# A change to a kernel

A Trainium2 kernel in raw Bass. Each change is traced through the code before it is run; then its result is given, and at the end why.

## The inputs

From the reference program:

~~~python
kernel_name = 'mk_sandwich_d2_jaxref_r4_0d4db4'
~~~

The reference program's inputs, by name, type and shape:

~~~text
L0_attn_x: float32 [2, 2048, 256]
L0_attn_rms1_w: float32 [256]
L0_attn_rms2_w: float32 [256]
L0_attn_W_in: float32 [1024, 256]
L0_attn_conv_w: float32 [512, 1, 4]
L0_attn_conv_b: float32 [512]
L0_attn_W_xproj: float32 [96, 512]
L0_attn_W_dt: float32 [512, 64]
L0_attn_b_dt: float32 [512]
L0_attn_A_log: float32 [512, 16]
L0_attn_D_skip: float32 [512]
L0_attn_W_out: float32 [256, 512]
L0_attn_W_router: float32 [8, 256]
L0_attn_gate_w: float32 [8, 512, 256]
L0_attn_up_w: float32 [8, 512, 256]
L0_attn_down_w: float32 [8, 256, 512]
L0_ffn_W_r: float32 [256, 256]
L0_ffn_W_k: float32 [256, 256]
L0_ffn_W_v: float32 [256, 256]
L0_ffn_mu_r: float32 [256]
L0_ffn_mu_k: float32 [256]
L1_attn_w_qkv: float32 [768, 256]
L1_attn_b_qkv: float32 [768]
L1_attn_w_o: float32 [256, 256]
L1_attn_b_o: float32 [256]
L1_ffn_ln1_weight: float32 [256]
L1_ffn_ln1_bias: float32 [256]
L1_ffn_ln2_weight: float32 [256]
L1_ffn_ln2_bias: float32 [256]
L1_ffn_qkv_weight: float32 [384, 256]
L1_ffn_proj_weight: float32 [256, 256]
L1_ffn_router_weight: float32 [8, 256]
L1_ffn_moe_w1: float32 [8, 256, 512]
L1_ffn_moe_w2: float32 [8, 512, 256]
~~~

## The kernel

This version passes the check below. Parts that the changes do not touch are left out, as marked.

~~~python
import concourse.bass as bass
from concourse import mybir
from contextlib import ExitStack
fp32 = mybir.dt.float32
bf16 = mybir.dt.bfloat16
i32 = mybir.dt.int32
u32 = mybir.dt.uint32
ALU = mybir.AluOpType
ACT = mybir.ActivationFunctionType
AX = mybir.AxisListType
P = 128
D = 256
# ... lines 13 to 16 left out
ED = 512
EC = ED // P
NS = 16
# ... lines 20 to 23 left out
NB = L // T
# ... lines 25 to 32 left out
def lin(unit, per, off):
    a, b, i = unit
    return per * b + off if i is None else i * (per * a) + (per * b + off)
class Link:
    def __init__(self, eng, sem, base=0, pad=None):
        self.eng, self.sem, self.n, self.base, self.pad = eng, sem, 0, base, pad
# ... lines 39 to 54 left out
    def sem(self, name):
        s = self.nc.alloc_semaphore(name=f"{self.tag}_{name}")
        self.sems.append(s)
        return s
# ... lines 59 to 91 left out
            pool.affine_select(out=per.ident[:], in_=per.ident[:], compare_op=ALU.not_equal, fill=1.0,
                               base=0, pattern=[[-1, P]], channel_multiplier=1).then_inc(s, 1)
            pool.memset(per.MU[:], 0.0).then_inc(s, 1)
            pool.memset(per.zero2[:], 0.0).then_inc(s, 1)
            pool.wait_ge(s, 4)
def mamba_phase(nc, io, per):
    H, LG, R2, ident = per.H, per.LG, per.R2, per.ident
    NBUF = 4
    with ExitStack() as ctx:
        m = Mem(nc, ctx, "a", per.sems)
        w_z = m.sb("w_z", [P, DC, ED])
        w_x = m.sb("w_x", [P, KC, DC, ED])
        w_proj = m.sb("w_proj", [P, EC, R + 2 * NS])
        w_dt = m.sb("w_dt", [R, ED])
        w_out = m.sb("w_out", [P, EC, D])
        w_router = m.sb("w_router", [P, DC, E])
        rms1 = m.sb("rms1", [P, DC])
        conv_b = m.sb("conv_b", [P, EC])
        b_dt = m.sb("b_dt", [P, EC])
        d_skip = m.sb("d_skip", [P, EC])
        a_log = m.sb("a_log", [P, EC, NS])
        a_neg = m.sb("a_neg", [P, EC, NS])
        diag_d = m.sb("diag_d", [P, EC, P])
        halfneg = m.sb("halfneg", [P, TJ, 2])
        xl = m.sb("xl", [P, TJ, D])
        mv = m.sb("mv", [P, TJ, 2])
        st = m.sb("st", [P, TJ, 6])
        pad = m.sb("pad", [P, 8])
        pv = m.sb("pv", [P, TJ, 2])
        neg = m.sb("neg", [P, TJ])
        pw = m.sb("pw", [P, TJ, 2])
        nb = m.sb("nb", [P, TJ, 2])
        st2 = m.sb("st2", [P, TJ, 6])
        mv2 = m.sb("mv2", [P, TJ, 2])
        ms = m.sb("ms", [P, TJ])
        eps_rms = m.sb("eps_rms", [P, TJ])
        shared = m.sb("shared", [P, DC * T])
        hn = shared[:].rearrange("p (a d) -> p a d", d=D)
        x1 = hn
        dbc = m.sb("dbc", [R + 2 * NS, T])
        hT = m.sb("hT", [P, DC, KC - 1 + T])
        halo = [m.sb(f"halo{s}", [P, DC, KC - 1]) for s in range(2)]
        xc = [m.sb(f"xc{s}", [P, EC, T]) for s in range(2)]
        z = [m.sb(f"z{s}", [P, EC, T]) for s in range(2)]
        delta = [m.sb(f"delta{s}", [P, EC, T]) for s in range(2)]
        u = [m.sb(f"u{s}", [P, EC, T]) for s in range(2)]
        b_bc = m.sb("b_bc", [P, NBUF, T])
        c_tok = [m.sb(f"c_tok{s}", [P, TJ, NS]) for s in range(2)]
        hs = [m.sb(f"hs{k}", [P, EC, T]) for k in range(NBUF)]
        carry = m.sb("carry", [P, 2, EC, NS])
        acc = [m.sb(f"acc{s}", [P, TJ, ED]) for s in range(2)]
# ... lines 143 to 149 stand in the diff
        hT_ps = [m.ps(f"h_ps{k}", [P, ED]) for k in range(2)]
        fx = m.ps("fx", [P, T])
        fy = m.ps("fy", [P, T])
        s_w = m.sem("weights")
        s_wm = m.sem("conv_weights")
        s_wx = m.sem("tap_weights")
        s_x = m.sem("x_loaded")
        s_rows = m.sem("rows_normed")
        s_rst = m.sem("rows_stored")
        s_const = m.sem("constants")
        s_prep = m.sem("prepared")
        s_mv = m.sem("moments")
        s_pv = m.sem("variance")
        s_rt = m.sem("rstd")
        s_pw = m.sem("shift")
        s_mv2 = m.sem("moments2")
        s_ms = m.sem("meansq")
        s_rr = m.sem("rms")
        s_hn = m.sem("hn")
        s_xn = m.sem("layer_norm")
        s_halo = m.sem("halo")
        s_full = {"X": m.sem("x_task_full"), "Y": m.sem("y_task_full")}
        s_free = {"X": m.sem("x_task_free"), "Y": m.sem("y_task_free")}
        s_zc = m.sem("z_silu")
        s_xc = m.sem("xc")
        s_bst = m.sem("b_rows_stored")
        s_bl = [m.sem(f"b_loaded{k}") for k in range(NBUF)]
        s_sp = m.sem("softplus_parts")
        s_q = m.sem("softplus_rounded")
        s_fix = m.sem("softplus_fix")
        s_sub = m.sem("softplus_fixed")
        s_ln = m.sem("ln")
        s_delta = m.sem("delta")
        s_u = m.sem("u")
        s_da = m.sem("dA")
        s_dbx = m.sem("dBx")
        s_scan = m.sem("scan")
# ... lines 187 to 193 stand in the diff
        s_x1 = m.sem("x1")
        s_yl = m.sem("last_y")
        s_yg = m.sem("last_y_gated")
        s_h1 = m.sem("x1_copied")
        s_d = m.sem("dve_chain")
        s_a = m.sem("act_chain")
        s_p = m.sem("pool_chain")
        EARLY = {1: ["y0"], 2: ["y3"], 3: ["f0", "f1"], 4: ["xc0.2"], 5: ["xc1.1"], 6: ["xc2.0"], 7: ["xc2.3"], 8: ["xc3.2"],
                 11: ["d2", "d3"], 12: ["z1"], 13: ["g0"]}
        LATE = {1: ["y1", "y2"], 2: ["o0"], 3: ["xc0.0", "xc0.1"], 4: ["xc0.3", "xc1.0"], 5: ["xc1.2", "xc1.3"],
                6: ["xc2.1", "xc2.2"], 7: ["xc3.0", "xc3.1"], 8: ["xc3.3", "o1"], 9: ["dt"], 10: ["d0", "d1"],
                11: ["ct", "z0"], 12: ["z2"], 13: ["g1", "z3"], 14: ["r"]}
        MID_ACT = {3: ["f0", "f1"], 6: ["xc1"], 7: ["xc2"], 10: ["dt"], 11: ["d2", "d3", "exp"], 12: ["z0", "z1"],
                   13: ["z2", "g0"], 14: ["z3"]}
        END_ACT = {4: ["xc0"], 8: ["silus"], 9: ["x1"], 10: ["d0", "d1"], 11: ["round", "ct"], 12: ["ln"], 13: ["g1"]}
        ON_X = ("y1", "y3", "f0", "xc0", "xc2", "o1", "d0", "d2", "ct", "z1", "z3", "g0")
        FRONT = ["f0", "f1", "xc0", "xc1", "xc2", "xc3", "dt", "d0", "d1", "d2", "d3", "ct", "z0", "z1", "z2", "z3"]
        def side(name):
            return "X" if name.split(".")[0] in ON_X else "Y"
        def first_parts(names, b):
            return [t.split(".")[0] for t in names if side(t) == b and ("." not in t or t.endswith(".0"))]
        SEQ = {b: [t for n in range(NS) for t in first_parts(EARLY.get(n, []) + LATE.get(n, []), b)] for b in "XY"}
# ... lines 216 to 223 stand in the diff
            if U is None:
                return FSEQ[b].index(name) + 1
            return lin(U, len(SEQ[b]), len(FSEQ[b]) + SEQ[b].index(name) + 1)
        def h2T_of(s):
            return acc[s][:, 0:DC, :]
        def loaded(U, n):
            return lin(U, 16 * (NS // NBUF), 16 * (n // NBUF + 1))
        def turned(U, n, j):
            return lin(U, NS * TJ, TJ * n + j + 1 + TURNED)
        def summed_count(U, n, j):
# ... lines 234 to 241 stand in the diff
        def slot(n, c):
            return SLOT[(n * EC + c) % (NS * EC)]
        def last_scan(n, c):
            g = n * EC + c - 1
            while SLOT[g % (NS * EC)] != slot(n, c):
                g -= 1
            return g
        def piled(U, n, j):
            return lin(U, NS * NPL, NPL * (n + 1) + PILED.index(j) + 1)
        ROWS = R + 2 * NS
        N_WEIGHTS = 16 * 11
        N_PREP = 1 + EC + 9
        PER_D = 2 * (2 + 2)
        SCANNED, TURNED, KEPT = EC, 8, 2 * NS
        def unit(i, hf):
            return (2, hf, i)
        def after(U):
            return (U[0], U[1] + 1, U[2])
        def before(U):
            return (U[0], U[1] - 1, U[2])
        block = ctx.enter_context(nc.Block())
        @block.sync
        def _(sp):
            xv = io["L0_attn_x"].rearrange("b (j p) d -> p (b j) d", p=P)
            sp.dma_start(xl[:], xv[:, 0:TJ, :]).then_inc(s_x, 16)
            sp.dma_start(w_m, io["w_in"][:, :, 0:ED]).then_inc(s_wm, 16)
            sp.dma_start(taps[:], io["conv_w"]).then_inc(s_wm, 16)
            for t, n in ((rms1, "rms1"), (conv_b, "conv_b"), (w_proj, "w_proj0"), (w_dt, "w_dt"), (b_dt, "b_dt"),
                         (a_log, "a_log"), (d_skip, "d_skip"), (w_out, "w_out"), (per.rms2, "rms2"), (w_router, "w_router0")):
                sp.dma_start(t[:], io[n]).then_inc(s_w, 16)
            sp.dma_start(w_z[:], io["w_in"][:, :, ED:]).then_inc(s_w, 16)
            rv = io["norm_rows"].rearrange("(t p) d -> p t d", p=P)
            sp.sem_inc(s_rst, 16)
            def store_b(s, q):
                rows = slice(q * NS // 2, (q + 1) * NS // 2)
                sp.dma_start(io["b_rows"][s, rows, :], dbc[R + q * NS // 2:R + (q + 1) * NS // 2, :]).then_inc(s_bst, 16)
            def load_b(n, s):
                sp.dma_start(b_bc[:, n % NBUF, :], io["b_rows"][s, n:n + 1, :].broadcast_to([P, T])).then_inc(s_bl[n % NBUF], 16)
            sp.wait_ge(s_free["Y"], FSEQ["Y"].index("dt") + 1)
            for q in range(2):
                store_b(0, q)
            sp.wait_ge(s_bst, 32)
            for n in range(NBUF):
                load_b(n, 0)
            with sp.Fori(0, NB) as i:
                for hf in range(2):
                    U = unit(i, hf)
                    F = after(U)
                    for n in range(NS):
                        if n == 1:
                            t0 = i * TJ + (BT if hf == 0 else TJ)
                            sp.wait_ge(s_xn, lin(U, 1, 1))
                            sp.dma_start(xl[:], xv[:, bass.ds(t0, TJ), :]).then_inc(s_x, 16)
                        if n == NS - NBUF:
                            sp.wait_ge(s_free["Y"], count("dt", U))
                            store_b(1 - hf, 0)
                        if n == NS - 1:
                            tile0 = i * TJ + (BT - TJ if hf == 0 else 0)
                            sp.wait_ge(s_rows, lin(U, 1, 1))
                            sp.dma_start(rv[:, bass.ds(tile0, TJ), :], hn).then_inc(s_rst, 16)
                        sp.wait_ge(s_dbx, lin(U, 2 * NS, 2 * n + 2))
                        if n == NS - NBUF:
                            store_b(1 - hf, 1)
                            sp.wait_ge(s_bst, lin(F, 32, 32))
                        load_b((n + NBUF) % NS, hf if n + NBUF < NS else 1 - hf)
            for k in range(NBUF):
                sp.wait_ge(s_bl[k], 16 * (2 * NB * (NS // NBUF) + 1))
            sp.wait_ge(s_rows, 2 * NB + 1)
            sp.dma_start(rv[:, TILES - TJ:, :], hn).then_inc(s_rst, 16)
            sp.wait_ge(s_rst, 16 * (2 * NB + 2))
        @block.gpsimd
        def _(pool):
            pool.memset(halfneg[:], -0.5).then_inc(s_const, 1)
            pool.memset(eps_rms[:], EPS_RMS).then_inc(s_const, 1)
            pool.memset(z[1][:], 0.0).then_inc(s_prep, 1)
            pool.memset(acc[1][:], 0.0).then_inc(s_prep, 1)
# ... lines 318 to 324 stand in the diff
                pool.tensor_tensor(pw[:], pv[:], halfneg[:], ALU.pow).then_inc(s_rt, 1)
                pool.wait_ge(s_rt, lin(F, 1, 1))
                pool.tensor_tensor(nb[:], pw[:], neg[:].unsqueeze(2).broadcast_to([P, TJ, 2]), ALU.mult).then_inc(s_pw, 1)
            def front_u(F, s, q):
                half = slice(2 * q, 2 * q + 2)
                pool.wait_ge(s_delta, lin(F, 2, q + 1))
                pool.tensor_tensor(u[s][:, half, :], delta[s][:, half, :], xc[s][:, half, :], ALU.mult).then_inc(s_u, 1)
            def rms(tile0, nth):
                pool.wait_ge(s_mv2, nth(1))
                pool.tensor_tensor(ms[:], mv2[:, :, 0], mv2[:, :, 0], ALU.mult).then_inc(s_ms, 1)
                pool.wait_ge(s_ms, nth(3) + -2)
                pool.tensor_tensor(ms[:], ms[:], eps_rms[:], ALU.add).then_inc(s_ms, 1)
                pool.wait_ge(s_ms, nth(3) + -1)
                pool.tensor_tensor(ms[:], ms[:], mv2[:, :, 1], ALU.add).then_inc(s_ms, 1)
                pool.wait_ge(s_ms, nth(3))
                pool.tensor_tensor(R2[:, bass.ds(tile0, TJ)], ms[:], halfneg[:, :, 0], ALU.pow).then_inc(s_rr, 1)
            def product(U, n, q, s):
# ... lines 342 to 356 stand in the diff
            for q in range(2):
                front_u(F0, 0, q)
                if q == 0:
                    pool.wait_ge(s_bl[0], 16)
                pool.wait_ge(s_u, q + 1)
                product(F0, 0, q, 0)
            with pool.Fori(0, NB) as i:
                for hf in range(2):
                    U = unit(i, hf)
                    F = after(U)
                    tile0 = i * TJ + (BT - TJ if hf == 0 else 0)
                    for n in range(NS):
                        if n == 2:
                            front_power(F)
                        if n == NS - 1:
                            pool.wait_ge(s_u, lin(F, 2, 2))
                        pool.wait_ge(s_turn, lin(U, NS * TJ, TJ * (n - 1) + TURNED))
                        pool.wait_ge(s_carry, lin(U, NS, n - 1 + KEPT))
# ... lines 375 to 381 stand in the diff
                            pool.wait_ge(s_xc, lin(F, 1, 1))
                            pool.wait_ge(s_free[side("xc3")], count("xc3", U))
# ... lines 384 to 390 stand in the diff
            link = Link(act, s_a)
            def moments(F):
                act.wait_ge(s_mv, lin(F, 1, 1))
                act.activation(neg[:], mv[:, :, 0], ACT.Copy, scale=-1.0)
                act.activation(pv[:, :, 0], mv[:, :, 1], ACT.Copy, bias=EPS_LN)
                act.activation(pv[:, :, 1], mv[:, :, 1], ACT.Copy, scale=1.0 + EPS_RMS, bias=EPS_LN * EPS_RMS).then_inc(s_pv, 1)
            def norms(F):
                act.wait_ge(s_pw, lin(F, 1, 1))
                for j in range(TJ):
                    last = act.activation(hn[:, j, :], xl[:, j, :], ACT.Identity, scale=pw[:, j, 1:2], bias=nb[:, j, 1:2])
                last.then_inc(s_hn, 1)
            def layer_norms(U, tile0):
                act.wait_ge(s_pw, lin(U, 1, 1))
                for j in range(TJ):
                    last = act.activation(H[:, bass.ds(tile0 + j, 1), :].rearrange("p a d -> p (a d)"), xl[:, j, :],
                                          ACT.Identity, scale=pw[:, j, 0:1], bias=nb[:, j, 0:1])
                last.then_inc(s_xn, 1)
            def evac(name, U, F, s, silu=False):
                b = side(name)
                ps = fx if b == "X" else fy
                done = s_free[b]
                act.wait_ge(s_full[b], count(name, U))
                k = int(name[-1]) if name[-1].isdigit() else 0
                if name in ("f0", "f1"):
                    act.activation(hT[:, k, KC - 1:], ps[:], ACT.Copy, scale=rms1[:, k:k + 1]).then_inc(done, 1)
                    if name == "f1":
                        act.wait_ge(s_free["X"], count("f0", U))
                        act.wait_ge(s_free["Y"], count("f1", U))
                        act.activation(hT[:, :, 0:KC - 1], halo[s][:], ACT.Copy).then_inc(s_halo, 1)
                        act.wait_ge(s_halo, lin(F, 2, 1))
                        act.activation(halo[s][:], hT[:, :, T:], ACT.Copy).then_inc(s_halo, 1)
                elif name[:2] == "xc":
                    if silu:
                        act.activation(xc[s][:, k, :], ps[:], ACT.Silu, bias=conv_b[:, k:k + 1]).then_inc(done, 1)
                    else:
                        act.activation(xc[s][:, k, :], ps[:], ACT.Copy).then_inc(done, 1)
                elif name[0] == "z":
                    act.activation(z[s][:, k, :], ps[:], ACT.Copy).then_inc(done, 1)
                elif name == "dt":
                    if U is not None:
                        act.wait_ge(s_bst, lin(U, 32, 32))
                    act.activation(dbc[:], ps[0:R + 2 * NS, :], ACT.Copy).then_inc(done, 1)
                elif name[0] == "d":
                    act.activation(u[s][:, k, :], ps[:], ACT.Abs, bias=b_dt[:, k:k + 1]).then_inc(s_sp, 1)
                    act.activation(delta[s][:, k, :], ps[:], ACT.Relu, bias=b_dt[:, k:k + 1]).then_inc(done, 1)
                elif name == "ct":
                    act.activation(c_tok[s][:], ps[:, 0:TJ * ROWS].rearrange("p (a n) -> p a n", n=ROWS)[:, :, R + NS:],
                                   ACT.Copy).then_inc(done, 1)
                elif name in ("g0", "g1"):
                    act.activation(h2T_of(s)[:, k, :], ps[:], ACT.Copy, scale=per.rms2[:, k:k + 1]).then_inc(done, 1)
            def copy_x1(tile0):
                for j in range(TJ):
                    last = act.activation(x1[:, j, :], H[:, bass.ds(tile0 + j, 1), :].rearrange("p a d -> p (a d)"), ACT.Copy)
                last.then_inc(s_h1, 1)
            def norm_rows(tile0):
                for j in range(TJ):
                    last = act.activation(hn[:, j, :], H[:, bass.ds(tile0 + j, 1), :].rearrange("p a d -> p (a d)"), ACT.Copy,
                                          scale=R2[:, bass.ds(tile0 + j, 1)])
                last.then_inc(s_rows, 1)
            def silus(U, F, s):
                for name in ("z2", "z3"):
                    act.wait_ge(s_free[side(name)], count(name, before(U)))
                act.activation(z[1 - s][:], z[1 - s][:], ACT.Silu).then_inc(s_zc, 1)
                for c in range(EC - 1):
                    act.wait_ge(s_free[side(f"xc{c}")], count(f"xc{c}", U))
                    last = act.activation(xc[s][:, c, :], xc[s][:, c, :], ACT.Silu, bias=conv_b[:, c:c + 1])
                last.then_inc(s_xc, 1)
                evac("xc3", U, F, s, silu=True)
            def softplus_exp(F, s):
                act.wait_ge(s_sp, lin(F, EC + 1, EC))
                act.activation(u[s][:], u[s][:], ACT.Exp, scale=-1.0).then_inc(s_sp, 1)
            def softplus_round(F, s):
                act.wait_ge(s_sp, lin(F, EC + 1, EC + 1))
                act.activation(acc[s][:].rearrange("p a b -> p (a b)"), u[s][:].rearrange("p a b -> p (a b)"), ACT.Copy,
                               bias=1.0).then_inc(s_q, 1)
            def softplus_ln(F, s):
                act.wait_ge(s_fix, lin(F, 2, 2))
                act.activation(u[s][:], u[s][:], ACT.Ln, bias=1.0).then_inc(s_ln, 1)
            def factor(U, n, c, s):
                k = n % NS
                act.wait_ge(s_scan, lin(U, NS * EC, last_scan(n, c) + 1 + SCANNED))
                act.activation(dA[slot(n, c)][:], delta[s][:, c, :], ACT.Exp, scale=a_neg[:, c, k:k + 1]).then_inc(s_da, 1)
            def copy_sums(U, s):
                for k, j in enumerate(PILED):
                    act.wait_ge(s_sum, piled(U, 0, j))
                    act.activation(acc[s][:, j, :], sum_ps[k][:], ACT.Copy).then_inc(s_sumc, 1)
            def weighted(U, n, j, s):
                if j not in OFF:
                    return
                act.wait_ge(s_turn, turned(U, n, j))
# ... lines 481 to 494 stand in the diff
            norms(F0)
            act.wait_ge(s_w, N_WEIGHTS)
            act.wait_ge(s_prep, N_PREP - 1 - EC)
            act.sem_inc(s_zc, 1)
            act.sem_inc(s_part, NO)
            for name in FRONT:
                if name == "xc0":
                    link(act.activation(a_neg[:], a_log[:], ACT.Exp))
                    act.activation(a_neg[:], a_neg[:], ACT.Copy, scale=-1.0).then_inc(s_prep, 1)
                    for c in range(EC):
                        act.activation(diag_d[:, c, :], ident[:], ACT.Copy, scale=d_skip[:, c:c + 1]).then_inc(s_prep, 1)
                if name == "ct":
                    softplus_exp(F0, 0)
                    softplus_round(F0, 0)
                if name == "z0":
                    softplus_ln(F0, 0)
                    for c in range(RING):
                        act.wait_ge(s_delta, c // 2 + 1)
                        act.activation(dA[slot(0, c)][:], delta[0][:, c, :], ACT.Exp, scale=a_neg[:, c, 0:1]).then_inc(s_da, 1)
                evac(name, None, F0, 0, silu=True)
                if name == "xc3":
                    for b in "XY":
                        act.wait_ge(s_free[b], max(FSEQ[b].index(t) for t in ("xc2", "xc3") if t in FSEQ[b]) + 1)
                    act.sem_inc(s_xc, 1)
            for b in "XY":
                act.wait_ge(s_free[b], len(FSEQ[b]))
            with act.Fori(0, NB) as i:
                for hf in range(2):
                    U = unit(i, hf)
                    F = after(U)
                    tile0 = i * TJ + (BT - TJ if hf == 0 else 0)
                    def task(name):
                        if name == "exp":
                            softplus_exp(F, 1 - hf)
                        elif name == "round":
                            softplus_round(F, 1 - hf)
                        elif name == "ln":
                            softplus_ln(F, 1 - hf)
                        elif name == "x1":
                            copy_x1(tile0)
                        elif name == "silus":
                            silus(U, F, 1 - hf)
                        else:
                            evac(name, U, F, 1 - hf)
                    for n in range(NS):
                        here = hf if n else 1 - hf
# ... lines 541 to 558 stand in the diff
                        if n == 2:
# ... lines 560 to 566 stand in the diff
                            norms(F)
                        if n == 14:
                            norm_rows(tile0)
                        for name in END_ACT.get(n, []):
                            task(name)
            end = (0, 2 * NB, None)
            for j in OFF:
                weighted(end, 0, j, 1)
            copy_sums(end, 1)
            act.wait_ge(s_free["Y"], len(FSEQ["Y"]) + 2 * NB * len(SEQ["Y"]) + 2)
            act.wait_ge(s_rst, 16 * (2 * NB + 1))
            copy_x1(TILES - TJ)
            for name in ("g0", "g1"):
                k = int(name[-1])
                act.wait_ge(s_full["Y"], len(FSEQ["Y"]) + 2 * NB * len(SEQ["Y"]) + 3 + k)
                act.activation(h2T_of(1)[:, k, :], fy[:], ACT.Copy, scale=per.rms2[:, k:k + 1]).then_inc(s_free["Y"], 1)
            act.wait_ge(s_rr, 2 * NB + 1)
            norm_rows(TILES - TJ)
        @block.vector
        def _(dve):
            dve.memset(hs[NBUF - 1][:], 0.0).then_inc(s_prep, 1)
            link = Link(dve, s_d, 0, pad)
            def stats(F):
                dve.wait_ge(s_x, lin(F, 16, 16))
                for j in range(TJ):
                    last = dve.bn_stats(st[:, j, :], xl[:, j, :])
                link(last, padded=True)
                for j in range(TJ):
                    last = dve.bn_aggr(mv[:, j, :], st[:, j, :])
                last.then_inc(s_mv, 1)
            def flat(t, q):
                return t[:].rearrange("p a b -> p (a b)")[:, q * 2 * T:(q + 1) * 2 * T]
            def softplus_fix(F, s):
                dve.wait_ge(s_q, lin(F, 1, 1))
                for q in range(2):
                    dve.scalar_tensor_tensor(out=flat(acc[s], q), in0=flat(acc[s], q), scalar=-1.0, in1=flat(u[s], q),
                                             op0=ALU.add, op1=ALU.subtract).then_inc(s_fix, 1)
            def softplus_sub(F, s):
                for q in range(2):
                    dve.wait_ge(s_fix, lin(F, 2, q + 1))
                    dve.tensor_tensor(flat(delta[s], q), flat(delta[s], q), flat(acc[s], q), ALU.subtract).then_inc(s_sub, 1)
            def softplus_add(F, s):
                dve.wait_ge(s_ln, lin(F, 1, 1))
                for q in range(2):
                    dve.wait_ge(s_sub, lin(F, 2, q + 1))
                    dve.tensor_tensor(flat(delta[s], q), flat(delta[s], q), flat(u[s], q), ALU.add).then_inc(s_delta, 1)
            def gated(U, c, s):
                b = side(f"y{c}")
                dve.wait_ge(s_full[b], count(f"y{c}", U))
                if c == 0:
                    dve.wait_ge(s_zc, lin(U, 1, 1))
# ... lines 618 to 634 left out
            def summed(U, n, j, s):
                if j not in ON:
# ... lines 637 to 640 left out
                if k == 0:
                    if j == 0:
                        dve.wait_ge(s_free[side("ct")], count("ct", before(U)))
                    dve.tensor_scalar(acc[s][:, j, :], hT_ps[j % 2][:], weight, None, ALU.mult).then_inc(s_acc, 1)
                    return
                dve.wait_ge(s_acc, lin(U, NS * ND, ND * (n - 1) + ON.index(j) + 1 + ND))
                dve.scalar_tensor_tensor(out=acc[s][:, j, :], in0=hT_ps[j % 2][:], scalar=weight,
                                         in1=acc[s][:, j, :], op0=ALU.mult, op1=ALU.add).then_inc(s_acc, 1)
# ... lines 649 to 658 left out
            dve.sem_inc(s_scan, SCANNED)
            dve.sem_inc(s_acc, ND)
# ... lines 661 to 719 left out
            end = (0, 2 * NB, None)
            for j in ON:
                summed(end, 0, j, 1)
# ... lines 723 to 737 left out
        def _(pe):
            pe.sem_inc(s_turn, TURNED)
            def output(ps, c, s):
                pe.matmul(ps[:], diag_d[:, c, :], xc[s][:, c, :], start=True, stop=False)
                for j in range(TJ):
                    last = pe.matmul(ps[:, j * P:(j + 1) * P], acc[s][:, j, c * P:(c + 1) * P], ident[:],
                                     start=False, stop=j == TJ - 1)
                return last
            def run(name, U, F, s, ps, part_=None):
                k = int(name[-1]) if name[-1].isdigit() else 0
                if name in ("f0", "f1"):
                    pe.wait_ge(s_hn, lin(F, 1, 1))
                    for j in range(TJ):
                        last = pe.transpose(ps[:, j * P:(j + 1) * P], hn[:, j, k * P:(k + 1) * P], ident[:])
                elif name[:2] == "xc":
                    for q in range(KC) if part_ is None else (part_,):
                        for d in range(DC):
                            last = pe.matmul(ps[:], w_x[:, q, d, k * P:(k + 1) * P], hT[:, d, q:q + T],
                                             start=q == 0 and d == 0, stop=q == KC - 1 and d == DC - 1)
                elif name[0] == "z":
                    for d in range(DC):
                        last = pe.matmul(ps[:], w_z[:, d, k * P:(k + 1) * P], hT[:, d, KC - 1:], start=d == 0, stop=d == DC - 1)
                elif name == "dt":
                    pe.wait_ge(s_xc, lin(F, 1, 1))
                    for c in range(EC):
                        last = pe.matmul(ps[0:R + 2 * NS, :], w_proj[:, c, :], xc[s][:, c, :], start=c == 0, stop=c == EC - 1)
                elif name == "ct":
                    for j in range(TJ):
                        last = pe.transpose(ps[:, j * ROWS:(j + 1) * ROWS], dbc[:, j * P:(j + 1) * P], ident[0:ROWS, 0:ROWS])
                elif name[0] == "d":
                    last = pe.matmul(ps[:], w_dt[:, k * P:(k + 1) * P], dbc[0:R, :], start=True, stop=True)
                elif name[0] == "y":
                    last = output(ps, k, s)
                elif name in ("o0", "o1"):
                    for j in range(2):
                        for c in range(EC):
                            last = pe.matmul(ps[:, j * D:(j + 1) * D], z[s][:, c, (2 * k + j) * P:(2 * k + j + 1) * P],
                                             w_out[:, c, :], start=c == 0, stop=c == EC - 1)
                elif name in ("g0", "g1"):
                    for j in range(TJ):
                        last = pe.transpose(ps[:, j * P:(j + 1) * P], x1[:, j, k * P:(k + 1) * P], ident[:])
                elif name == "r":
                    for j in range(TJ):
                        for d in range(DC):
                            last = pe.matmul(ps[:, j * E:(j + 1) * E], h2T_of(s)[:, d, j * P:(j + 1) * P],
                                             w_router[:, d, :], start=d == 0, stop=d == DC - 1)
                return last
            def task(name, U, F, s):
                whole, _, part_ = name.partition(".")
                b = side(name)
                if part_ in ("", "0"):
                    if not (U is None and count(whole, U) == 1):
                        pe.wait_ge(s_free[b], count(whole, U) + -1)
                    if whole == "xc0":
                        pe.wait_ge(s_halo, lin(F, 2, 2))
                    if whole in ("d0", "ct"):
# ... lines 794 to 800 stand in the diff
                    if whole == "g0":
                        pe.wait_ge(s_h1, lin(U, 1, 1))
                    if whole == "r":
                        pe.wait_ge(s_free["X"], count("g0", U))
                last = run(whole, U, F, s, fx if b == "X" else fy, int(part_) if part_ else None)
                if part_ in ("", str(KC - 1)):
                    last.then_inc(s_full[b], 1)
            def turn(U, n, j):
                q, m_ = (j - 2, n) if j >= 2 else (j + 2, n - 1)
                if q in ON:
                    pe.wait_ge(s_acc, lin(U, NS * ND, ND * m_ + ON.index(q) + 1 + ND))
                else:
                    pe.wait_ge(s_part, lin(U, NS * NO, NO * m_ + OFF.index(q) + 1 + NO))
                if j == 0:
                    pe.wait_ge(s_scan, lin(U, NS * EC, n * EC + SCANNED))
                for c in range(EC):
                    last = pe.transpose(hT_ps[j % 2][:, c * P:(c + 1) * P], hs[(n - 1) % NBUF][:, c, j * P:(j + 1) * P], ident[:])
                last.then_inc(s_turn, 1)
            def pile(U, n, j):
                pe.wait_ge(s_part, part_count(U, n, j))
                if n == 1:
                    pe.wait_ge(s_sumc, lin(U, NPL, PILED.index(j) + 1))
                pe.matmul(sum_ps[PILED.index(j)][:], ident[:], part[:, j // 2, :], start=n == 1, stop=n == 0).then_inc(s_sum, 1)
            F0 = (0, 0, None)
            pe.wait_ge(s_w, N_WEIGHTS)
            pe.wait_ge(s_wx, 1)
            for name in FRONT:
                task(name, None, F0, 0)
# ... lines 829 to 834 stand in the diff
                    F = after(U)
                    for n in range(NS):
                        turn(U, n, 0)
                        turn(U, n, 1)
                        if n != 1:
                            pile(U, n - 1, 3)
                        for name in EARLY.get(n, []):
# ... lines 842 to 847 stand in the diff
                            task(name, U, F, 1 - hf)
            end = (0, 2 * NB, None)
            for j in range(TJ):
# ... lines 851 to 859 stand in the diff
                output(last_y[c], c, 1).then_inc(s_yl, 1)
            pe.wait_ge(s_yg, EC)
            y_end = len(FSEQ["Y"]) + 2 * NB * len(SEQ["Y"])
            for q, name in enumerate(("o0", "o1", "g0", "g1", "r")):
                pe.wait_ge(s_free["Y"], y_end + q)
                if name == "g0":
                    pe.wait_ge(s_h1, 2 * NB + 1)
                run(name, None, F0, 1, fy).then_inc(s_full["Y"], 1)
def routing_phase(nc, io, per, tag, load_weights):
    LG = per.LG
    G = TILES * E
    CH = 4
    PT = PAIRS // CH
    with ExitStack() as ctx:
        m = Mem(nc, ctx, tag, per.sems)
        mx = m.sb("mx", [P, TILES])
        prob = m.sb("prob", [P, TILES, E])
        rsum = m.sb("rsum", [P, TILES])
        v8 = m.sb("v8", [P, TILES, 8])
        i8 = m.sb("i8", [P, TILES, 8], u32)
        idx = m.sb("idx", [P, TILES, 2])
        lane = m.sb("lane", [P, E])
        one_hot = [m.sb(f"one_hot{k}", [P, TILES, E]) for k in range(2)]
        picks = m.sb("picks", [P, TILES, E], bf16)
        before = m.sb("before", [P, P], bf16)
        ones = m.sb("ones", [P, P], bf16)
        onesf = m.sb("onesf", [P, TILES])
        upto = m.sb("upto", [P, E, TILES])
        pos = m.sb("pos", [P, TILES, E])
        cnt = m.sb("cnt", [P, E])
        cnt_i = m.sb("cnt_i", [P, E], i32)
        tiles_f = m.sb("tiles_f", [P, E])
        cum = m.sb("cum", [P, E])
        base = m.sb("base", [P, E])
        hit = m.sb("hit", [P, TILES, E])
        slot_f = m.sb("slot_f", [P, PAIRS])
        slot_i = m.sb("slot_i", [P, 2, PAIRS], i32)
        col = m.sb("col", [P, PAIRS], bf16)
        row = m.sb("row", [P, PAIRS], bf16)
        lanes = m.sb("lanes", [P, P], bf16)
        number = m.sb("number", [P, PAIRS], bf16)
        part = m.sb("part", [P, 1])
        in_row = m.sb("in_row", [P, PAIRS, P], bf16)
        in_col = m.sb("in_col", [P, PAIRS, NP], bf16)
        marks = m.sb("marks", [P, PAIRS, 2, NP], bf16)
        who = m.sb("who", [P, NP])
        none = m.sb("none", [P, NP])
        whose = m.sb("whose", [P, NP])
        step_i = m.sb("step_i", [1, NP])
        plan_f = m.sb("plan_f", [1, NP])
        rank_ps = m.ps("rank", [P, G])
# ... lines 911 to 929 left out
        def _(pool):
# ... lines 931 to 937 left out
            pool.iota(part[:], pattern=[[0, 1]], base=0, channel_multiplier=1, allow_small_or_imprecise_dtypes=True).then_inc(s_c, 1)
# ... lines 939 to 943 left out
        def _(act):
# ... lines 945 to 947 left out
            for q in range(CH):
                t = slice(q * PT, (q + 1) * PT)
                act.wait_ge(s_col, q + 1)
                act.activation(marks[:, t, 0, :], in_col[:, t, :], ACT.Copy, scale=part[:, 0:1]).then_inc(s_lane, 1)
# ... lines 952 to 1242 left out
    def add(self, dve, link, U, s, t0, old=None):
        x = self.x
        dve.wait_ge(self.s_sc, lin(U, 1, 1))
        dve.tensor_tensor(x[:, bass.ds(t0, TJ), :], x[:, bass.ds(t0, TJ), :] if old is None else old, self.r[s][:],
                          ALU.add).then_inc(self.s_x, 1)
        dve.wait_ge(self.s_x, lin(U, 1, 1))
        link.carry_wait()
        if not self.again:
            return
        for j in range(TJ):
            last = dve.bn_stats(self.st2[:, j, :], x[:, t0 + j, :])
        link(last, padded=True)
        for j in range(TJ):
            last = dve.bn_aggr(self.agg2[:, j, :], self.st2[:, j, :])
        link(last, padded=True)
        dve.tensor_copy(self.per.MV[:, bass.ds(t0, TJ), :], self.agg2[:])
        last = dve.tensor_scalar(self.v2[s][:, 0, :], self.agg2[:, :, 1], EPS_LN, None, ALU.add)
        if self.twice:
            last = dve.tensor_scalar(self.v2[s][:, 1, :], self.agg2[:, :, 1], 1.0 + EPS_LN, EPS_LN * EPS_LN, ALU.mult, ALU.add)
        last.then_inc(self.s_v2, 1)
# ... lines 1263 to 1322 left out
            def add(u):
                if x_in is not None:
                    dve.wait_ge(s_xl[u % 2], 16 * (u // 2 + 1))
                res.add(dve, link, (0, u, None), u % 2, u * TJ, xl[u % 2][:] if x_in is not None else None)
# ... lines 1327 to 1367 left out
def channel_mix_phase(nc, io, per, x):
    with ExitStack() as ctx:
# ... lines 1370 to 1437 left out
        def _(dve):
            for s in range(2):
                dve.memset(halo[s][:], 0.0).then_inc(s_halo, 1)
            dve.sem_inc(s_mix, 2)
# ... lines 1442 to 1466 left out
            def body(U, s, n):
# ... lines 1468 to 1478 left out
                elif n == 1:
# ... lines 1480 to 1521 left out
def attention_matrix_phase(nc, io, per, x):
    with ExitStack() as ctx:
# ... lines 1524 to 1604 left out
        def _(pe):
            pe.wait_ge(s_c, 5)
            pe.sem_inc(s_g, 2)
# ... lines 1608 to 1656 left out
def attend_phase(nc, io, per, x):
# ... lines 1658 to 1663 left out
    with ExitStack() as ctx:
# ... lines 1665 to 1687 left out
        part = m.sb("part", [P, 2, Q, D])
# ... lines 1689 to 1867 left out
        def _(dve):
# ... lines 1869 to 1918 left out
            for n in range(N + LATE_R):
# ... lines 1920 to 1936 left out
                if has(o):
                    dve.wait_ge(s_d, c_pr)
                    for q in range(Q):
                        hk = slice(q * NHEAD, (q + 1) * NHEAD)
                        dve.tensor_tensor(heads(part[:, 0, q, :]), group(qkv[o % 2][:, q, D + 3 * KV:]), probs(pr[:, 0, hk]), ALU.mult)
                        last = dve.tensor_tensor(heads(part[:, 1, q, :]), group(qkv[o % 2][:, q, D + KV:D + 2 * KV]), probs(pr[:, 1, hk]),
                                                 ALU.mult)
                    c_part = mark(last)
                if has(o):
                    dve.wait_ge(s_d, c_part)
                    dve.tensor_tensor(att[o % 2][:, Q:, :], part[:, 0], part[:, 1], ALU.add).then_inc(s_att, 1)
# ... lines 1948 to 2171 left out
~~~

## The check

Each version is built for the chip and then run in the instruction-level simulator with its race detector on. The run must end, and the outputs must be finite and agree with the reference within bounds. A version can fail by a data race, a semaphore race, a deadlock, NaN or inf, wrong values, a read of memory that it has not written, or a refusal by the build. The simulator fills memory that was never written with NaN and refuses most reads of bytes that still belong to an earlier tile.

## Change 1, to the kernel above

~~~diff
--- before.py
+++ after.py
@@ -143,7 +143,7 @@
         part = m.sb("part", [P, TJ // 2, ED])
         w_m = hs[0][:, 0:DC, :]
         taps = hs[1]
-        RING = 3
+        RING = 2
         dA = [m.ps(f"dA{c}", [P, T]) for c in range(RING)]
         sum_ps = [m.ps(f"sum{k}", [P, ED]) for k in range(EC - RING)]
         last_y = dA + sum_ps
@@ -187,7 +187,6 @@
         s_turn = m.sem("h_transposed")
         s_acc = m.sem("summed_by_dve")
         s_part = m.sem("weighted_by_act")
-        s_add = m.sem("summed_by_pool")
         s_sum = m.sem("summed_by_pe")
         s_sumc = m.sem("sum_copied")
         s_carry = m.sem("carry")
@@ -216,8 +215,7 @@
         FSEQ = {b: [t for t in FRONT if side(t) == b] for b in "XY"}
         OFF = (1, 3)
         ON = tuple(j for j in range(TJ) if j not in OFF)
-        ND, NO, ADDS = len(ON), len(OFF), NS - 1
-        ADDED, PILED = OFF[0], OFF[1:]
+        ND, NO, PILED = len(ON), len(OFF), OFF
         NPL = len(PILED)
         def count(name, U):
             b = side(name)
@@ -234,8 +232,6 @@
             return lin(U, NS * ND, ND * n + ON.index(j) + 1 + ND)
         def part_count(U, n, j):
             return lin(U, NS * NO, NO * n + OFF.index(j) + 1 + NO)
-        def added_count(U, n, j):
-            return lin(U, ADDS, (n - 1 if n > 1 else 0) + 2)
         SLOT = [g % RING for g in range(NS * EC)]
         if RING == 3:
             SLOT[-1] = 1
@@ -318,7 +314,6 @@
             pool.memset(xc[1][:], 0.0).then_inc(s_prep, 1)
             pool.memset(part[:], 0.0).then_inc(s_prep, 1)
             pool.memset(H[:, BT - TJ:BT, :], 0.0).then_inc(s_prep, 1)
-            pool.sem_inc(s_add, 1)
             pool.wait_ge(s_const, 2)
             def front_power(F):
                 pool.wait_ge(s_pv, lin(F, 1, 1))
@@ -342,15 +337,6 @@
                 half = slice(2 * q, 2 * q + 2)
                 pool.tensor_tensor(hs[n % NBUF][:, half, :], u[s][:, half, :],
                                    b_bc[:, n % NBUF:n % NBUF + 1, :].broadcast_to([P, 2, T]), ALU.mult).then_inc(s_dbx, 1)
-            def add(U, n, j, s):
-                if j != ADDED or n == 1:
-                    return
-                pool.wait_ge(s_part, part_count(U, n, j))
-                if n == 0:
-                    pool.wait_ge(s_add, added_count(U, 0, j) + -1)
-                elif n > 2:
-                    pool.wait_ge(s_add, added_count(U, n - 1, j))
-                pool.tensor_tensor(acc[s][:, j, :], acc[s][:, j, :], part[:, j // 2, :], ALU.add).then_inc(s_add, 1)
             F0 = (0, 0, None)
             front_power(F0)
             pool.wait_ge(s_xc, 1)
@@ -375,7 +361,6 @@
                         pool.wait_ge(s_bl[(n + 1) % NBUF], loaded(U, n + 1))
                         for q in range(2):
                             product(U, n + 1, q, hf if n + 1 < NS else 1 - hf)
-                            add(U, n, 2 * q + 1, hf if n else 1 - hf)
                         if n == 12:
                             rms(tile0, lambda per_: lin(U, per_, per_))
                         if n == NS - 3:
@@ -384,7 +369,6 @@
                             for q in range(2):
                                 front_u(F, 1 - hf, q)
             end = (0, 2 * NB, None)
-            add(end, 0, ADDED, 1)
             rms(TILES - TJ, lambda per_: per_ * (2 * NB + 1))
         @block.scalar
         def _(act):
@@ -481,14 +465,8 @@
                 k = (n - 1) % NS
                 if n == 1 and j == OFF[0]:
                     act.wait_ge(s_free[side("ct")], count("ct", before(U)))
-                if j in PILED:
-                    act.wait_ge(s_sum, piled(U, n - 1, j))
-                    to = part[:, j // 2, :]
-                elif n == 1:
-                    to = acc[s][:, j, :]
-                else:
-                    act.wait_ge(s_add, added_count(U, 0, j) + -1 if n == 0 else added_count(U, n - 1, j))
-                    to = part[:, j // 2, :]
+                act.wait_ge(s_sum, piled(U, n - 1, j))
+                to = part[:, j // 2, :]
                 act.activation(to, hT_ps[j % 2][:], ACT.Copy, scale=c_tok[s][:, j, k:k + 1]).then_inc(s_part, 1)
             F0 = (0, 0, None)
             moments(F0)
@@ -541,18 +519,18 @@
                         there = hf if n + 1 < NS else 1 - hf
                         if n == NS - 1:
                             act.wait_ge(s_delta, lin(F, 2, 2))
-                        factor(U, n, 3, hf)
+                        factor(U, n, 2, hf)
                         weighted(U, n, 1, here)
                         if n == 1:
                             copy_sums(U, 1 - hf)
-                        factor(U, n + 1, 0, there)
+                        factor(U, n, 3, hf)
                         act.activation(carry[:, here, :, (n - 1) % NS], hs[(n - 1) % NBUF][:, :, T - 1],
                                        ACT.Copy).then_inc(s_carry, 1)
                         if n == 0:
                             layer_norms(U, i * TJ + BT * hf)
                         for name in MID_ACT.get(n, []):
                             task(name)
-                        factor(U, n + 1, 1, there)
+                        factor(U, n + 1, 0, there)
                         weighted(U, n, 3, here)
                         if n == 9:
                             act.wait_ge(s_free[side("o1")], count("o1", U))
@@ -560,7 +538,7 @@
                             act.wait_ge(s_rst, lin(U, 16, 16))
                         if n == 14:
                             act.wait_ge(s_rr, lin(U, 1, 1))
-                        factor(U, n + 1, 2, there)
+                        factor(U, n + 1, 1, there)
                         if n == 1:
                             moments(F)
                         if n == 2:
@@ -794,7 +772,6 @@
                         pe.wait_ge(s_free[side("dt")], count("dt", U))
                     if whole == "y0":
                         pe.wait_ge(s_acc, lin(U, NS * ND, 2 * ND))
-                        pe.wait_ge(s_add, lin(U, ADDS, 2))
                         pe.wait_ge(s_sumc, lin(U, NPL, NPL))
                     if whole == "o0":
                         pe.wait_ge(s_free["X"], count("y3", U))
@@ -829,6 +806,7 @@
             pe.wait_ge(s_prep, N_PREP)
             for k in range(NPL):
                 pe.matmul(sum_ps[k][:], ident[:], z[1][:, 0, :], start=True, stop=False)
+            pe.sem_inc(s_sum, 1)
             with pe.Fori(0, NB) as i:
                 for hf in range(2):
                     U = unit(i, hf)
@@ -842,6 +820,7 @@
                             task(name, U, F, 1 - hf)
                         turn(U, n, 2)
                         turn(U, n, 3)
+                        pile(U, n, 1)
                         if n == 0:
                             pile(U, 0, 3)
                         for name in LATE.get(n, []):
@@ -851,9 +830,9 @@
                 turn(end, 0, j)
                 if j == 1:
                     pile(end, -1, 3)
-            pile(end, 0, 3)
+            for j in PILED:
+                pile(end, 0, j)
             pe.wait_ge(s_acc, lin(end, NS * ND, 2 * ND))
-            pe.wait_ge(s_add, lin(end, ADDS, 2))
             pe.wait_ge(s_sumc, (2 * NB + 1) * NPL)
             pe.wait_ge(s_da, 2 * NB * NS * EC + RING)
             for c in range(EC):
~~~

### Trace

1. The diff hunk by hunk.
- `RING` 3→2: `dA` takes 2 PSUM banks and `sum_ps` 2. `last_y` keeps 4 entries.
- `s_add` goes.
- `ADDED`/`ADDS` go. `PILED = OFF = (1, 3)`, `NPL` = 2.
- `added_count` goes.
- Pool: the seed of `s_add`, `add` and its calls go.
- ACT `weighted`: every off tile waits on `s_sum` and writes `part`.
- ACT step: the four `factor` calls shift back by one chunk.
- PE: `y0` loses the `s_add` wait; `s_sum` is seeded by 1; `pile(U, n, 1)` follows `turn(U, n, 3)`; the tail piles both tiles and loses its `s_add` wait.

2. PSUM space. Before: 3 `dA` + 1 `sum` + 2 `hT_ps` + `fx` + `fy` = 8. After: 2 + 2 + 2 + 1 + 1 = 8. Each tile is at most one 2 KiB bank, so the eight banks hold.

3. Do the `s_sum` counts agree with PE order? `piled` gives 32u + 2(n+1) + index + 1. Unit u starts at 32u + 1, thanks to the seed.
- Step 0: `pile(-1,3)` → 2, and `piled(-1,3)` = 2. `pile(0,1)` → 3, wanted 3. `pile(0,3)` → 4, wanted 4.
- Step 1: no tile-3 pile; `pile(1,1)` → 5, wanted 2·2+0+1 = 5.
- Step 2: `pile(1,3)` → 6, wanted 6; `pile(2,1)` → 7, wanted 7.
- Step 8: `pile(7,3)` → 18, wanted 18; `pile(8,1)` → 19, wanted 19.
- Step 15: `pile(14,3)` → 32; `pile(15,1)` → 33, which is the next unit's 32 + 1 = `piled(-1,1)`.
All counts agree. The tail: `pile(end,-1,3)` → +2, then `for j in PILED` → +3, +4, which is what `copy_sums(end, 1)` waits for.

4. Is the seed a semaphore race? `pe.sem_inc(s_sum, 1)` precedes every counted pile on the same sequencer, and the two zeroing matmuls carry no increment. Value 1 guards only the first write of `part[:, 0, :]`, which no pile has read. The memset of `part` is behind ACT's `wait_ge(s_prep, N_PREP - 1 - EC)`, that is 9, the count of the memsets. No fault there.

5. `part` overwritten too early? `weighted(n,1)` waits for `piled(U, n-1, 1)`, the completion of the matmul that read `part[:,0]`; `weighted(n,3)` waits likewise for `part[:,1]`. Read after write: `pile(U,n,1)` waits `part_count` = 32u+2n+3. `s_part` starts at 2, and `weighted(n,1)` is increment 2n+1, giving 2n+3. Both directions are guarded.

6. Accumulation in `sum_ps[0]`. Unit 0: z[1] (zero) with start, then `pile(0,1)`; copied, and belonging to no real unit. `pile(1,1)` has `start=n == 1`, then n=2..15, then n=0 of the next unit: 16 states, with `k = (n-1) % NS` running 0..15. The restart waits `s_sumc` ≥ 2u+1, the copy of index 0; `pile(1,3)` waits 2u+2. The Trainium skill's PSUM page says a `first_mm` clears its bank's written-bits; each sum has its own bank, so neither clears the other. ACT reads bank 0 after count 3, while PE's `pile(0,3)` writes bank 1, so no collision.

7. Who now writes `acc[s][:, 1, :]`? `copy_sums` writes j=1 and j=3 at step 1, with s = 1-hf. `y0` waits `s_sumc` ≥ 2u+2, covering both, and `s_acc` for tiles 0 and 2. The same `acc[1-hf]` is reused by `softplus_round` at step 11 and by `h2T_of` at 13, after the y matmuls whose `s_full` lies behind later PE results ACT waits for. Tile 1 is no longer accumulated in `acc` over steps 1..15. The pool's removed waits guarded only its own add; `product` keeps its `s_turn` and `s_carry` waits.

8. Ring of two. `SLOT[g] = g % 2`, so `last_scan(n,c)` = 4n+c-2. ACT's order: prologue g=0,1; step 0 g=2,3,4,5; step 8 g=34..37; step 15 g=62,63,64,65. Factor g waits for scan g-2, the previous reader of that slot, and is increment g+1 of `s_da`. The end target `2 * NB * NS * EC + RING` equals 2 + 64 per unit. Those last two factors waited for scans 62 and 63, so writing `last_y` into `dA` finds its readers finished.

9. Does `factor(U, 0, 2, 0)` read `delta[0][:, 2]` unguarded? The prologue used to wait `s_delta` 2 at c=2; now c=0,1 wait only 1. The first loop factor waits `s_scan` ≥ 0+1+4 = 5. The seed is 4, so scan 0 must complete. `softplus_add` issues both halves in one function, and the first scan needs exponentials computed from its result. The PSUM page calls VectorE's queue strict FIFO, with engine-attached updates on completion. `norms` uses the same form, incrementing only on its last activation. The DVE prologue call is left out, but scan 0 can hardly precede it. Later units have `s_delta` at lin(F,2,2) in step 15. Ordered, though indirectly.

10. Deadlock from later factors? Scan (n,3) now needs `factor(n,3)`, which follows `weighted(n,1)` and, at n=1, `copy_sums`. `weighted(n,1)` needs `turn(n,1)`, behind `turn(n,0)`, which needs `summed(n-1,2)` and the scans of n-1. The DVE tail calls `summed` only for n=0, so in-loop sums do not lag a step. `copy_sums` needs only step-0 piles. No edge returns to scan (n,3).

11. The MID tasks now precede `factor(n+1,0)`. They need EARLY tasks of step n, which PE issues before `turn(n,2)`, and DVE's `summed(n,2)` needs that turn; so no scan of n+1 is demanded. The waits for `moments(F)` at n=1 and `o1` at n=9 now have scan (n+1,1) as the furthest one fed, formerly one further. The DVE placement of those jobs is left out; placed within their own step, they close. `turn(n,3)` already waits for the same `weighted(n,1)` as `pile(n,1)`, so that pile adds no blocking except at n=1, where `y0` has already waited `s_sumc`.

12. Tail: ACT's `weighted(end,0,1)` waits +1, available at once; `turn(end,3)` waits for it; the piles, copies and `wait_ge(s_sumc, (2 * NB + 1) * NPL)` follow in order. It drains.

13. Weighing. No printed fault remains. The riskiest new access is the first `factor(U, 0, 2, 0)` read of `delta`, closed by `act.wait_ge(s_scan, ...)` at 5. The remaining doubt is the unseen DVE order against the shorter ring. The forecast is a pass.

Verdict before the run: it passes the check (chance of passing: 84 in 100).

### Result

The version passed the check. It also gave the right result on a Trainium2 chip.

## Why change 1 passed

A near version deadlocked:

~~~text
DeadlockException: Deadlock detected!
simulate(): machine quiescent with 30 timeline(s) still parked — deadlock:
  core 0 I-134: parked on SemWait { wait: SyncWait { sync_type: semaphore, id: 138, ant_name: Some("a_dBx"), wait_mode: sem_ge_reg, wait_value: None, wait_reg: Some("SP_tmp_131") }, receive_overhead_ns: 0 }
  core 0 I-13959: parked on SemWait { wait: SyncWait { sync_type: semaphore, id: 120, ant_name: Some("a_y_task_full"), wait_mode: sem_ge_reg, wait_value: None, wait_reg: Some("DVE_tmp_2252") }, receive_overhead_ns: 11 }
[cut]
~~~

From that version to this one:

~~~diff
--- before.py
+++ after.py
@@ -807,4 +807,5 @@
             for k in range(NPL):
                 pe.matmul(sum_ps[k][:], ident[:], z[1][:, 0, :], start=True, stop=False)
+            pe.sem_inc(s_sum, 1)
             with pe.Fori(0, NB) as i:
                 for hf in range(2):
~~~

The easiest place to break was the `s_sum` count that `copy_sums` meets. `piled` gives 3 and 4 for tiles 1 and 3 of unit 0 at n=0. Before `y0` of step 1, PE issues only three counted piles: `pile(U, n - 1, 3)`, `pile(U, n, 1)` and `pile(U, 0, 3)` at n=0. With `pe.sem_inc(s_sum, 1)` they bring 2, 3 and 4, so both copies run.

Without that line they bring 1, 2 and 3. The earlier `weighted` waits still pass: 1 and 2 at step 0, then 3 for tile 1 at step 1. ACT then stops in `copy_sums` at 4. The pile that would bring 4 is `pile(U, 1, 1)`, which PE issues after `y0`. PE is held at `y0` by `pe.wait_ge(s_sumc, lin(U, NPL, NPL))`, which asks for 2 while only tile 1 was copied. That closes the cycle.

The near version differs only in this line and deadlocked. Its message shows DVE parked on `a_y_task_full`, likely the `gated` wait for `y0`, and a wait on `a_dBx`, likely SP's `s_dbx` wait. The ACT and PE entries are cut, so the pair at the centre comes from the code. The rule, that a wait needs its full count from increments issued ahead of the block, is the code's own arithmetic.

The trace in hindsight. The forecast was right. Step 3 decided it: its counts 2, 3, 4, then 5, 6, 7 and 32, 33 recount correctly. Step 4 holds for the seed, though only six of the nine increments it calls memsets are printed, and it does not show what a missing seed does.

Step 11, "They need EARLY tasks of step n": false for several; `dt` at 10 is fed by LATE 9, `xc1` at 6 by LATE 5, `z3` at 14 by LATE 13. Step 11, for `o1`, "scan (n+1,1) as the furthest one fed, formerly one further": at that wait only `factor(U, n + 1, 0, there)` has been issued, formerly (n+1,1). Neither changes the outcome.

Steps 9, 10 and 11 leaned on left-out DVE order; the passing run settles the deadlock doubt, and reported no race over `delta`.

To carry over. When a second accumulated tile joins a shared counting semaphore, list the increments issued before each blocking wait of the first trip and compare them with the formula's values; one missing seed can leave the last wait one short of a producer queued behind its own consumer.
